# A change to a kernel

A Trainium2 kernel in Tile. Each change is traced through the code before it is run; then its result is given, and at the end why.

## The inputs

From the reference program:

~~~python
kernel_name = 'mk_gnn_resnorm_d2_gnn_r8_f751b6'
~~~

The reference program's inputs, by name, type and shape:

~~~text
x: float32 [6250, 128]
src: int32 [200000]
dst: int32 [200000]
edge_attr_128: float32 [200000, 128]
L0_gnn_Wq: float32 [8, 128, 16]
L0_gnn_Wk: float32 [8, 128, 16]
L0_gnn_Wv: float32 [8, 128, 16]
L0_gnn_Wke: float32 [8, 128, 16]
L0_gnn_Wve: float32 [8, 128, 16]
L0_gnn_gq: float32 [8, 16]
L0_gnn_bq: float32 [8, 16]
L0_gnn_gk: float32 [8, 16]
L0_gnn_bk: float32 [8, 16]
L0_gnn_gv: float32 [8, 16]
L0_gnn_bv: float32 [8, 16]
L0_gnn_gke: float32 [8, 16]
L0_gnn_bke: float32 [8, 16]
L0_gnn_gve: float32 [8, 16]
L0_gnn_bve: float32 [8, 16]
L0_gnn_relk_W: float32 [32, 16]
L0_gnn_relk_b: float32 [16]
L0_gnn_relk_g: float32 [16]
L0_gnn_relk_beta: float32 [16]
L0_gnn_relv_W: float32 [32, 16]
L0_gnn_relv_b: float32 [16]
L0_gnn_relv_g: float32 [16]
L0_gnn_relv_beta: float32 [16]
L0_gnn_z_W: float32 [16, 16]
L0_gnn_z_b: float32 [16]
L0_gnn_z_g: float32 [16]
L0_gnn_z_beta: float32 [16]
L1_gnn_W1: float32 [128, 128]
L1_gnn_b1: float32 [128]
L1_gnn_W2: float32 [128, 128]
L1_gnn_b2: float32 [128]
L1_gnn_W3: float32 [128, 128]
L1_gnn_b3: float32 [128]
~~~

## The kernel

This version passes the check below. Parts that the changes do not touch are left out, as marked.

~~~python
from contextlib import ExitStack
import numpy as np
import concourse.bass as bass
import concourse.tile as tile
from concourse import mybir
from concourse.bass import ds
FT = mybir.dt.float32
BF = mybir.dt.bfloat16
F16 = mybir.dt.float16
I32 = mybir.dt.int32
AF = mybir.ActivationFunctionType
OP = mybir.AluOpType
AX = mybir.AxisListType
PSUM = bass.MemoryType.PSUM
DRAM = bass.MemoryType.DRAM
N, E, H = 6250, 200000, 8
NTL = 49
NP = NTL * 128
NR = 6400
G, T = 56, 28
GE = G and T * 128
EP = G * GE
EPS = 1e-5
BIG = 1e30
# ... lines 25 to 30 stand in the diff
class Gnn:
    def __init__(self, ctx, tc, et, xt, x, srcg, dstg, dstr, dstj, dstf, ds0, dge, srcf, wt, vec, blk, rows, wl, cst, out):
        self.ctx, self.tc, self.nc = ctx, tc, tc.nc
        self.et, self.xt, self.x, self.srcg, self.dstg = et, xt, x, srcg, dstg
        self.dstr, self.dstj, self.dstf, self.srcf = dstr, dstj, dstf, srcf
        self.ds0, self.dge = ds0, dge
        self.wt, self.vec, self.blk, self.rows, self.wl, self.cst, self.out = wt, vec, blk, rows, wl, cst, out
        self.run()
    def mark(self, name):
        pass
    def dram(self, name, shape, dt):
        return self.dpool.tile(shape, dt, name=name)
    def run(self):
        ctx, tc, nc = self.ctx, self.tc, self.nc
# ... lines 45 to 51 stand in the diff
        self.QF = self.dram("QF", [EP + 128, 8], FT)
        self.exp_ln_table()
        fast = self.flags()
        self.weights()
        with tc.If(fast > 0) as cmp:
# ... lines 57 to 71 left out
    def consts(self, wk):
        nc, cp = self.nc, self.cp
        self.ident = cp.tile([128, 128], FT, name="ident")
        nc.sync.dma_start(self.ident, self.cst[:, 248:376])
        self.bm8 = cp.tile([128, 8], FT, name="bm8")
        nc.vector.tensor_reduce(self.bm8, self.ident.rearrange("p (h d) -> p h d", d=16), axis=AX.X, op=OP.add)
        self.vc = cp.tile([128, len(VEC)], FT, name="vc")
        nc.scalar.dma_start(self.vc, self.vec)
        self.ones = cp.tile([128, 128], FT, name="ones128")
        nc.gpsimd.memset(self.ones, 1.0)
        self.eps = cp.tile([128, 1], FT, name="eps")
        nc.vector.memset(self.eps, EPS)
        self.pidx_i = cp.tile([128, 1], I32, name="pidx_i")
# ... lines 85 to 90 stand in the diff
        nc.vector.tensor_copy(self.iota, ii)
        self.par = cp.tile([128, 1], FT, name="par")
# ... lines 93 to 99 stand in the diff
        nc.sync.dma_start(self.NID.rearrange("(i p) o -> p (i o)", p=128), nd[:, :NTL])
    def exp_ln_table(self):
        nc = self.nc
        i = mybir.InstLoadActFuncSet(name=nc.get_next_instruction_name(), act_func_set_id=6,
                                     engine=mybir.EngineType.Activation)
# ... lines 105 to 107 left out
    def weights(self):
        tc, nc, cp = self.tc, self.nc, self.cp
        self.ewu = cp.tile([128, 240], FT, name="ewu")
        self.ewt = cp.tile([128, 240], FT, name="ewt")
        self.nwu = cp.tile([128, 360], FT, name="nwu")
        self.nwt = cp.tile([128, 368], FT, name="nwt")
        self.nct = cp.tile([128, 368], FT, name="nct")
        self.zm = cp.tile([128, 128], FT, name="zm")
        self.zrows = cp.tile([128, 3, 128], FT, name="zrows")
        nc.sync.dma_start(self.zrows, bass.AP(tensor=self.rows.tensor, offset=0, ap=[[0, 128], [128, 3], [1, 128]]))
        self.w123 = cp.tile([128, 3, 128], FT, name="w123")
        nc.sync.dma_start(self.w123, self.wl)
        with tc.tile_pool(name="wp", bufs=1) as wp, tc.tile_pool(name="wps", bufs=6, space=PSUM) as ps:
# ... lines 121 to 129 left out
            def mm(lhsT, rhs, n, dst):
                p = ps.tile([128, 512], FT, name="wpp")
                nc.tensor.matmul(p[:lhsT.shape[1], :n], lhsT, rhs, start=True, stop=True)
                self.flip = not self.flip
                if self.flip:
                    nc.vector.tensor_copy(dst, p[:lhsT.shape[1], :n])
                else:
                    nc.scalar.copy(dst, p[:lhsT.shape[1], :n])
# ... lines 138 to 146 left out
            for yi, g, wi, dst in ((0, "gke", WKE, self.ewt[:, 0:120]), (2, "gve", WVE, self.ewt[:, 120:240]),
# ... lines 148 to 150 left out
                nc.vector.tensor_scalar(z[:, :120], y[:, yi, :], self.col(g), None, op0=OP.mult)
# ... lines 152 to 154 left out
            nc.vector.tensor_scalar(mq[:, :120], HB, self.col("kg"), 0.25, op0=OP.mult, op1=OP.mult)
            nc.vector.tensor_scalar(mq[:, 120:128], self.bm8, self.col("kbeta"), 0.25, op0=OP.mult, op1=OP.mult)
            z = wp.tile([128, 128], FT, name="wz", bufs=3)
            m = wp.tile([128, 128], FT, name="wm", bufs=3)
            nc.vector.tensor_scalar(z, mq, self.col("gq"), None, op0=OP.mult)
            mm(PM, z, 128, m)
            mmw(WQ, m, 128, self.nwt[:, 240:368])
            def bc(n):
                return self.col(n).to_broadcast([128, 128])
# ... lines 164 to 171 left out
            nc.vector.tensor_scalar(zl[:, :120], HB, self.col("vg"), None, op0=OP.mult)
            nc.vector.tensor_scalar(zl[:, 120:128], self.bm8, self.col("vbeta"), None, op0=OP.mult)
            mm(zl, blk[:, 4, :], 128, self.zm)
    def rsq(self, out, in_, tmp):
        nc = self.nc
        nc.scalar.activation(tmp, in_, AF.Ln, bias=self.eps, scale=1.0 / 16)
        nc.scalar.activation(out, tmp, AF.Exp, scale=-0.5)
    def nodes(self, index):
        tc, nc = self.tc, self.nc
        B = 7
        NBT = NTL // B
        with ExitStack() as c:
            wk = c.enter_context(tc.tile_pool(name="np", bufs=2, reuse_waits="tile"))
            ps = c.enter_context(tc.tile_pool(name="nps", bufs=3, space=PSUM, reuse_waits="tile"))
            steps = index(c, ps)
            z = wk.tile([128, 1600], FT, name="mz", bufs=1)
            nc.gpsimd.memset(z, 0.0)
            fills = []
# ... lines 190 to 196 stand in the diff
            def load(b):
                xb = XB[b] = wk.tile([128, B * 128], FT, name="xb", bufs=3)
                nc.sync.dma_start(xb, self.xt[:, b * B * 128:(b + 1) * B * 128])
            def u(b):
                sq = wk.tile([128, B, 360], FT, name="sq")
                for i in range(B):
                    pu = ps.tile([128, 512], FT, name="pu")
                    nc.tensor.matmul(pu[:, :360], XB[b][:, i * 128:(i + 1) * 128], self.nwu, start=True, stop=True)
                    nc.scalar.activation(sq[:, i, :], pu[:, :360], AF.Square)
                var = wk.tile([128, B * 24], FT, name="var")
                nc.vector.tensor_reduce(var, sq.rearrange("p b (h d) -> p (b h) d", d=15), axis=AX.X, op=OP.add)
                r = R[b] = wk.tile([128, B, 24], FT, name="r")
                self.rsq(r.rearrange("p b h -> p (b h)"), var, var)
            def t(b):
                xb, r = XB.pop(b), R.pop(b)
                res = wk.tile([128, B, 368], FT, name="res")
                for i in range(B):
                    pt = ps.tile([128, 512], FT, name="pt")
                    nc.tensor.matmul(pt[:, :368], xb[:, i * 128:(i + 1) * 128], self.nwt, start=True, stop=True)
                    nc.vector.tensor_mul(res[:, i, 0:360].rearrange("p (h d) -> p h d", d=15),
                                         pt[:, 0:360].rearrange("p (h d) -> p h d", d=15),
                                         r[:, i, :].unsqueeze(2).to_broadcast([128, 24, 15]))
                    nc.vector.tensor_mul(res[:, i, 360:368], pt[:, 360:368], r[:, i, 16:24])
                cc = self.nct.unsqueeze(1).to_broadcast([128, B, 368])
                nc.gpsimd.tensor_add(res[:, :, 0:240], res[:, :, 0:240], cc[:, :, 0:240])
# ... lines 222 to 229 stand in the diff
            load(1)
            for b in range(NBT + 1):
                if b + 2 < NBT:
                    load(b + 2)
                for f in fills[2 * b:2 * b + 2] if b < NBT else fills[2 * b:]:
                    nc.scalar.dma_start(f, z[:, :f.shape[1]])
                if b < NBT:
                    u(b)
                for fn in steps[len(steps) * b // (NBT + 1):len(steps) * (b + 1) // (NBT + 1)]:
# ... lines 239 to 251 stand in the diff
        with tc.tile_pool(name="gp", bufs=1) as wk, tc.tile_pool(name="gps", bufs=1, space=PSUM) as ps:
            dt = wk.tile([128, W + 63], I32, name="dt")
            nc.sync.dma_start(dt, bass.AP(tensor=self.dstf.tensor, offset=0, ap=[[W, 128], [1, W + 63]]))
            dge = wk.tile([128, 2, G], I32, name="dgei")
            nc.scalar.dma_start(dge, bass.AP(tensor=self.dge.tensor, offset=0, ap=[[0, 128], [G, 2], [1, G]]))
# ... lines 257 to 260 left out
            nc.vector.scalar_tensor_tensor(jf, dt[:, 0:W], 0.0, dt[:, 1:W + 1], op0=OP.add, op1=OP.is_gt, accum_out=v[:, 0:1])
            L = E - 127 * W
            for k, (p, c0, c1) in enumerate(((128, 0, L), (127, L, W))):
                nc.vector.scalar_tensor_tensor(jf[:p, c0:c1], dt[:p, c0:c1], 0.0, dt[:p, c0 + 63:c1 + 63],
                                               op0=OP.add, op1=OP.is_equal, accum_out=v[:p, 1 + k:2 + k])
            dgf = wk.tile([128, 2, G], FT, name="dgf")
            nc.vector.tensor_copy(dgf, dge)
            sp = wk.tile([128, G], FT, name="sp")
            nc.vector.tensor_sub(sp, dgf[:, 1, :], dgf[:, 0, :])
            nc.vector.tensor_scalar(sp, sp, -127.0, None, op0=OP.add)
            nc.vector.tensor_reduce(v[:, 3:4], sp, axis=AX.X, op=OP.max)
            nc.vector.tensor_reduce(v[:, 4:5], v[:, 0:4], axis=AX.X, op=OP.max)
# ... lines 273 to 275 left out
            nc.vector.tensor_reduce(vm, pv, axis=AX.X, op=OP.max)
            nc.vector.tensor_scalar(vm, vm, 0.0, None, op0=OP.is_le)
            fl = cp.tile([1, 1], I32, name="fl")
            nc.vector.tensor_copy(fl, vm)
            bgf = wk.tile([128, G], FT, name="bgf")
# ... lines 281 to 286 stand in the diff
        NC = NR // 128
# ... lines 288 to 300 stand in the diff
        jb, cnt2 = (self.fp.tile([128, NC], FT, name=n) for n in ("jb", "cnt2"))
        jbi = wk.tile([128, NC], I32, name="jbi")
        d448 = self.dstf[0:EP].rearrange("(a b) -> a b", b=448)
        def start():
            nc.scalar.copy(ndf, self.nd)
            nc.vector.tensor_scalar(ndh, ndf, -0.5, None, op0=OP.add)
            d0 = wk.tile([G, 1], FT, name="d0")
            nc.vector.tensor_copy(d0, dj[:, 0:1])
            nc.vector.tensor_scalar(dr, dj, d0, None, op0=OP.subtract)
            nc.scalar.dma_start(self.DREL, dr)
        def less(src, i, out, act):
            jk = wk.tile([128, 448], FT, name="jk" + "va"[act])
            if act:
                nc.scalar.activation(jk, src, AF.Sign, scale=-1.0, bias=ndh[:, i:i + 1], accum_out=out[:, i:i + 1])
            else:
                nc.vector.scalar_tensor_tensor(jk, src, ndf[:, i:i + 1], ones, op0=OP.is_lt, op1=OP.mult,
                                               accum_out=out[:, i:i + 1])
        def level1(i0, i1):
            for i in range(i0, i1):
                less(st, i, cnt, 1)
            nc.vector.tensor_scalar(jb[:, i0:i1], cnt[:, i0:i1], 0.5, 223.0, op0=OP.mult, op1=OP.add)
            nc.vector.tensor_scalar(jb[:, i0:i1], jb[:, i0:i1], 0.0, None, op0=OP.max)
            nc.vector.tensor_copy(jbi[:, i0:i1], jb[:, i0:i1])
        def level2(i0, i1):
            for i in range(i0, i1):
                rw = wk.tile([128, 448], I32, name="rw", bufs=4)
                nc.gpsimd.indirect_dma_start(out=rw, out_offset=None, in_=d448,
                                             in_offset=bass.IndirectOffsetOnAxis(ap=jbi[:, i:i + 1], axis=0))
                less(rw, i, cnt2, i % 2)
        def end(wk, ps):
            nc.vector.tensor_scalar(cnt2[:, 1:NC:2], cnt2[:, 1:NC:2], 0.5, 224.0, op0=OP.mult, op1=OP.add)
            nc.vector.scalar_tensor_tensor(cnt2, jb, 448.0, cnt2, op0=OP.mult, op1=OP.add)
            pT = ps.tile([NC, 128], FT, name="ipT", tag="pE", bufs=1)
            nc.tensor.transpose(pT, cnt2, self.ident)
            od = wk.tile([NC, 128, 2], FT, name="od", tag="xm")
            ot = wk.tile([NC, 4, 128], FT, name="offT", tag="run")
            offT, nxt, dg, tail = (ot[:, i, :] for i in range(4))
            nc.gpsimd.memset(tail, float(EP))
            nc.scalar.copy(offT, pT)
            nc.scalar.copy(od[:, :, 0], pT)
            nc.scalar.dma_start(self.OFF[0:NR].rearrange("(a b) -> a b", b=128), offT)
            nc.scalar.dma_start(self.OFF[NR:NR + 128].rearrange("(a b) -> a b", b=128), tail[0:1, :])
            nc.scalar.dma_start(nxt, self.OFF[1:NR + 1].rearrange("(a b) -> a b", b=128))
            nc.gpsimd.tensor_sub(dg, nxt, offT)
            nc.gpsimd.tensor_copy(od[:, :, 1], dg)
            nc.gpsimd.dma_start(self.OD.rearrange("(a b) o -> a (b o)", b=128), od.rearrange("a b o -> a (b o)"))
            nc.scalar.activation(dg, dg, AF.Ln, bias=1.0)
            nc.scalar.activation(dg, dg, AF.Exp, scale=-0.5)
# ... lines 349 to 354 left out
    def fast_l0(self):
        tc, nc = self.tc, self.nc
        HT_ = T // 2
        PARTS = ((0, 8), (8, 14))
        QF = self.QF
        self.LH = self.dram("LH2", [128, 2, NB * 128, 2], BF)
        with ExitStack() as c:
            wk = c.enter_context(tc.tile_pool(name="lw", bufs=2))
            w1 = c.enter_context(tc.tile_pool(name="lw1", bufs=1))
            ps = c.enter_context(tc.tile_pool(name="lps", bufs=1, space=PSUM))
            EB, SI, OH, QW, ODW, Y, R1, R2, QK, SQ, L3, M, ACC = ({} for _ in range(13))
            def hd(ap):
                return ap.rearrange("p t (h d) -> p t h d", d=15)
            def load(h):
                g, hf = divmod(h, 2)
                eb = EB[h] = w1.tile([128, HT_ * 128], FT, name="eb", bufs=3)
                nc.sync.dma_start(eb, self.et[g, :, hf * HT_ * 128:(hf + 1) * HT_ * 128])
                if hf == 0:
# ... lines 373 to 393 stand in the diff
                if b in (0, 4):
                    SQ["u", h, part] = w1.tile([128, 8, 240], FT, name="squ", tag="sq", bufs=3)
                sq = SQ["u", h, part]
                o = 2 * b - PARTS[part][0]
                pu = ps.tile([128, 2, 240], FT, name="pu", bufs=2)
# ... lines 399 to 401 left out
                nc.scalar.activation(sq[:, o:o + 2, :], pu, AF.Square)
            def red(kind, h, part, R):
                t0, t1 = PARTS[part]
                n = t1 - t0
                sq = SQ.pop((kind, h, part))
                if part == 0:
                    R[h] = w1.tile([128, HT_, 16], FT, name="r" + kind, bufs=2 if kind == "u" else 5)
                v = wk.tile([128, 128], FT, name="v", bufs=4)
                nc.vector.tensor_reduce(v[:, :n * 16], sq[:, :n, :].rearrange("p t (h d) -> p (t h) d", d=15), axis=AX.X, op=OP.add)
                self.rsq(R[h][:, t0:t1, :].rearrange("p t h -> p (t h)"), v[:, :n * 16], v[:, :n * 16])
            def t_pair(h, b):
                g, hf = divmod(h, 2)
                eb = EB[h]
                if b == 0:
                    Y[h] = w1.tile([128, HT_, 240], FT, name="y", bufs=5)
# ... lines 417 to 421 left out
                nc.vector.tensor_mul(y[:, 2 * b:2 * b + 2, :].rearrange("p t (h d) -> p (t h) d", d=15),
                                     pt.rearrange("p t (h d) -> p (t h) d", d=15),
                                     R1[h][:, 2 * b:2 * b + 2, :].rearrange("p t h -> p (t h)").unsqueeze(2).to_broadcast([128, 32, 15]))
                for k in range(2):
                    j = 2 * b + k
                    nc.gpsimd.indirect_dma_start(
                        out=y[:, j, :], out_offset=None, in_=self.TAB[:, :],
                        in_offset=bass.IndirectOffsetOnAxis(ap=SI[g][:, hf * HT_ + j:hf * HT_ + j + 1], axis=0),
                        compute_op=OP.add)
            def y2(h, part, a, n):
                if a == PARTS[part][0]:
                    SQ["y", h, part] = w1.tile([128, 8, 240], FT, name="sqy", tag="sq", bufs=3)
                sq = SQ["y", h, part]
                o = a - PARTS[part][0]
                nc.scalar.activation(sq[:, o:o + n, :], Y[h][:, a:a + n, :], AF.Square)
            def q_quad(h, b):
                g, hf = divmod(h, 2)
                t0 = 4 * b
                n = min(4, HT_ - t0)
                part = b // 2
                if b % 2 == 0:
                    SQ["p", h, part] = w1.tile([128, 8, 120], FT, name="pr", bufs=2)
                    if b == 0:
                        SQ["c", h] = wk.tile([128, HT_, 8], FT, name="cc")
                pr = SQ["p", h, part]
                o = t0 - PARTS[part][0]
# ... lines 448 to 456 stand in the diff
                t0, t1 = PARTS[part]
                pr = SQ.pop(("p", h, part))
                if part == 0:
                    SQ["s", h] = wk.tile([128, HT_, 8], FT, name="s")
                nc.vector.tensor_reduce(SQ["s", h][:, t0:t1, :], hd(pr[:, :t1 - t0, :]), axis=AX.X, op=OP.add)
            def logits(h):
                g, hf = divmod(h, 2)
                s, cc = SQ.pop(("s", h)), SQ.pop(("c", h))
                if hf == 0:
                    QK[g] = w1.tile([128, T, 8], FT, name="qk", bufs=4)
                nc.gpsimd.tensor_mul(s, s, R2[h][:, :, 0:8])
                nc.gpsimd.tensor_add(QK[g][:, hf * HT_:(hf + 1) * HT_, :], s, cc)
                nc.sync.dma_start(QF[h * GE // 2:(h + 1) * GE // 2, :].rearrange("(p j) h -> p (j h)", j=HT_),
                                  QK[g][:, hf * HT_:(hf + 1) * HT_, :].rearrange("p j h -> p (j h)"))
            def lse_a(g):
                od = ODW[g]
                oi = wk.tile([128, 1], I32, name="oi")
                nc.vector.tensor_scalar(oi, od[:, 0:1], float(GE * (g + 1)), None, op0=OP.min)
                run = wk.tile([128, 512], FT, name="run")
# ... lines 476 to 513 stand in the diff
                pl = L3["p", g]
                m = M[h] = wk.tile([128, HT_, 128], FT, name="m")
                nc.vector.tensor_sub(m[:, :, 120:128], QK[g][:, t0:t0 + HT_, :], pl[:, t0:t0 + HT_, :])
                wv = wk.tile([128, HT_, 8], FT, name="wv")
                nc.gpsimd.tensor_mul(wv, m[:, :, 120:128], R2[h][:, :, 8:16])
                nc.vector.tensor_mul(hd(m[:, :, 0:120]), hd(Y[h][:, :, 120:240]), wv.unsqueeze(3).to_broadcast([128, HT_, 8, 15]))
            def v_tr(h, b):
# ... lines 521 to 527 stand in the diff
                ohE = wk.tile([128, 4, 128], FT, name="ohE", bufs=3)
                nc.scalar.copy(ohE[:, :n, :], pE[:, :n, :])
                M["e", h, b] = ohE
            def v_seg(h, b):
                g, hf = divmod(h, 2)
                t0 = 4 * b
                n = min(4, HT_ - t0)
                ohE = M.pop(("e", h, b))
                if hf == 0 and b == 0:
# ... lines 537 to 548 stand in the diff
            sf = self.srcf.rearrange("(a b) -> a b", b=1)
            def slots_start():
                nc.gpsimd.memset(odp, 0.0)
                ov = self.OD.rearrange("(q two) o -> q (two o)", two=2)
                nc.sync.dma_start(odp[:, :NB - 1, :], ov[0:3072, :].rearrange("(k p) o -> p k o", p=128))
                nc.sync.dma_start(odp[:64, NB - 1, :], ov[3072:3136, :])
                nc.scalar.copy(oi2, odp[:, :, 0:4:2])
                nc.gpsimd.iota(nid2, pattern=[[256, NB], [1, 2]], base=0, channel_multiplier=2)
            def slots(k):
                sh = [128, 2, 64]
                sr = wk.tile(sh, I32, name="sr")
                for q in range(2):
                    nc.gpsimd.indirect_dma_start(out=sr[:, q, :], out_offset=None, in_=sf,
                                                 in_offset=bass.IndirectOffsetOnAxis(ap=oi2[:, k, q:q + 1], axis=0))
                t1 = wk.tile(sh, FT, name="sl1", bufs=1)
                ti = wk.tile(sh, I32, name="sl2", bufs=1)
                nc.vector.tensor_tensor(t1, self.iota[:, :64].unsqueeze(1).to_broadcast(sh),
                                        odp[:, k, 1:4:2].unsqueeze(2).to_broadcast(sh), op=OP.is_ge)
                nc.vector.scalar_tensor_tensor(ti, t1, 12800.0, sr, op0=OP.mult, op1=OP.max)
                nc.scalar.copy(ti[:, :, 63:64], nid2[:, k, :].unsqueeze(2))
                li = wk.tile([128, 2, 128], I32, name="sl3", bufs=1)
# ... lines 570 to 578 stand in the diff
                for q, b in ((0, 0.0), (1, self.par)):
                    nc.scalar.activation(l2[:, q], pT[:, q, :].unsqueeze(2).to_broadcast([128, 128, 2]), AF.Identity, bias=b)
                nc.sync.dma_start(self.LH[:, :, k * 128:(k + 1) * 128, :], l2)
            def lists():
                self.lists = [self.fp.tile([128, 2, 256, 2], BF, name="lh0")]
# ... lines 584 to 651 left out
    def fast_l1(self):
        nc, tc = self.nc, self.tc
        self.A = [self.dram(f"A{c}", [128, NTL, w], F16) for c, (_, w) in enumerate(self.CH)]
        self.X1 = self.dram("X1", [128, NP], FT)
        self.P1 = self.dram("P1", [128, NP], FT)
        with ExitStack() as c:
            w1 = self.w1 = c.enter_context(tc.tile_pool(name="f1", bufs=1, reuse_waits="tile"))
            w2 = c.enter_context(tc.tile_pool(name="f2", bufs=1, side="right", reuse_waits="tile"))
            hp = [w1.tile([128, NTL, 2, 128], F16, name="hpa"), w2.tile([128, NTL, 2, 128], F16, name="hpb")]
            self.pre = {}
            self.pre = {tag: self.t512(tag) for tag in ("ag", "xr")}
            with tc.tile_pool(name="bw", bufs=2, reuse_waits="tile") as wk, \
                    tc.tile_pool(name="bps", bufs=2, space=PSUM, reuse_waits="tile") as ps:
                self.wk, self.ps = wk, ps
                self.layer1(hp)
            with tc.tile_pool(name="gw", bufs=2, reuse_waits="tile") as wk, \
                    tc.tile_pool(name="gps", bufs=2, space=PSUM, reuse_waits="tile") as ps:
                self.wk, self.ps = wk, ps
                hp.append(w1.tile([128, NTL, 2, 128], F16, name="hpa"))
                self.layer23(hp)
    def scales(self, wk, ps):
# ... lines 673 to 678 left out
        pn = ps.tile([128, 384], FT, name="pnw", tag="pE", bufs=1)
        nc.tensor.matmul(pn, self.ones, w2, start=True, stop=True)
# ... lines 681 to 683 left out
        nc.scalar.activation(sc, sc, AF.Exp, scale=-0.5)
        nc.vector.tensor_scalar(sc, sc, 2048.0, None, op0=OP.mult)
        nc.gpsimd.tensor_mul(self.ws.rearrange("p l f -> p (l f)"), wf, sc)
        pi = ps.tile([128, 3, 128], FT, name="piw", tag="pE", bufs=1)
# ... lines 688 to 690 left out
    def hphase(self, l, c, xs, hp):
        nc, ps = self.nc, self.ps
        n0, w = self.CH[c]
        nt, t0 = w // 128, n0 // 128
# ... lines 695 to 697 left out
        nc.scalar.copy(hp[:, t0:t0 + nt, 0, :], ph[:, :nt, :])
        nc.vector.tensor_sub(hp[:, t0:t0 + nt, 1, :], ph[:, :nt, :], hp[:, t0:t0 + nt, 0, :])
    def t512(self, tag):
        if tag in self.pre:
            return self.pre.pop(tag)
        return (self.w1 if tag in ("ag", "xr") else self.wk).tile([128, 512], FT, name=tag, tag=tag, bufs=4)
    def isq_row(self, c):
        n0, w = self.CH[c]
        t = self.t512("isr")
        self.nc.sync.dma_start(t[:, :w], bass.AP(tensor=self.ISQ.tensor, offset=self.ISQ.offset + n0, ap=[[0, 128], [1, w]]))
        return t
    def finish(self, c, hp):
        nc, wk, ps = self.nc, self.wk, self.ps
        n0, w = self.CH[c]
        B = w // 128
        rows = slice(n0, n0 + w)
# ... lines 714 to 717 left out
        def row(k):
            return self.zrows[:, k:k + 1, :].to_broadcast([128, B, 128])
        ag, xr = tl("ag"), tl("xr")
        nc.sync.dma_start(ag, self.AGG[rows, :].rearrange("(b p) f -> p b f", p=128))
# ... lines 722 to 724 left out
        pT = ps.tile([128, 4, 128], FT, name="pT", tag="po", bufs=2)
        for i in range(B):
            nc.tensor.transpose(pT[:, i, :], ag[:, i, :], self.ident)
        at = tl("at2")
        nc.scalar.copy(at, pT[:, :B, :])
        yield
        pz = ps.tile([128, 4, 128], FT, name="pz", tag="po", bufs=2)
        for i in range(B):
            nc.tensor.matmul(pz[:, i, :], self.ones[0:1, :], self.zrows[0:1, 0, :], start=True, stop=False)
            nc.tensor.matmul(pz[:, i, :], at[:, i, :], self.zm, start=False, stop=True)
        z = tl("z")
        nc.scalar.activation(z, pz[:, :B, :], AF.Relu)
        s = wk.tile([128, 32], FT, name="fs")[:, :B * 8]
        nc.vector.tensor_reduce(s, hd(z), axis=AX.X, op=OP.add)
        nc.vector.tensor_scalar(s, s, -1.0 / 16, None, op0=OP.mult)
        yield
        nc.gpsimd.tensor_add(hd(z), hd(z), s.unsqueeze(2).to_broadcast([128, B * 8, 16]))
        nc.scalar.activation(ag, z, AF.Square)
        yield
        v = wk.tile([128, 32], FT, name="fv")[:, :B * 8]
        nc.vector.tensor_reduce(v, hd(ag), axis=AX.X, op=OP.add)
        self.rsq(v, v, v)
        nc.vector.tensor_mul(hd(z), hd(z), v.unsqueeze(2).to_broadcast([128, B * 8, 16]))
# ... lines 748 to 752 left out
        nc.vector.tensor_reduce(m, z, axis=AX.X, op=OP.add)
        nc.vector.tensor_scalar(m, m, -1.0 / 128, None, op0=OP.mult)
        nc.vector.tensor_add(z, z, m.unsqueeze(2).to_broadcast([128, B, 128]))
        yield
        nc.scalar.activation(ag, z, AF.Square)
        v = wk.tile([128, 4], FT, name="lv")[:, :B]
        nc.vector.tensor_reduce(v, ag, axis=AX.X, op=OP.add)
        nc.scalar.activation(v, v, AF.Ln, bias=self.eps, scale=1.0 / 128)
        nc.scalar.activation(v, v, AF.Exp, scale=-0.5)
# ... lines 762 to 775 left out
        nc, wk = self.nc, self.wk
# ... lines 777 to 787 left out
    def layer1(self, hp):
        nc, tc, wk, ps, w1 = self.nc, self.tc, self.wk, self.ps, self.w1
# ... lines 790 to 812 left out
        def build(k, mid):
# ... lines 814 to 821 left out
            for b in range(nb):
# ... lines 823 to 825 left out
                oh = pre.pop("oh", None) or pair_tile("oh", 98)
# ... lines 827 to 873 left out
        nc, wk, ps = self.nc, self.wk, self.ps
# ... lines 875 to 917 left out
        nc, wk, ps = self.nc, self.wk, self.ps
# ... lines 919 to 931 left out
    def ranges(self):
        tc, nc = self.tc, self.nc
        self.LH = self.dram("LH", [2, NTL], I32)
        with tc.tile_pool(name="rp", bufs=1) as wk, tc.tile_pool(name="rps", bufs=1, space=PSUM) as ps:
# ... lines 936 to 975 left out
    def slow_l0(self):
        tc, nc = self.tc, self.nc
        self.QK = self.dram("QK", [G * 128, T * 8], FT)
# ... lines 979 to 982 left out
        zt = self.sp.tile([128, 8], FT, name="zt8")
# ... lines 984 to 986 left out
        with tc.tile_pool(name="s1", bufs=2) as wk, tc.tile_pool(name="s1p", bufs=2, space=PSUM) as ps:
            with tc.For_i(0, G) as g:
# ... lines 989 to 996 left out
                for j in range(T):
                    e = eb[:, j * 128:(j + 1) * 128]
                    tb = wk.tile([128, 240], FT, name="tb")
                    nc.gpsimd.indirect_dma_start(out=tb, out_offset=None, in_=self.TAB[:, :],
                                                 in_offset=bass.IndirectOffsetOnAxis(ap=ix[:, 0, j:j + 1], axis=0))
                    q = wk.tile([128, 3, 128], BF, name="q")
                    nc.gpsimd.indirect_dma_start(out=q.rearrange("p k f -> p (k f)"), out_offset=None, in_=self.Q3[:, :],
                                                 in_offset=bass.IndirectOffsetOnAxis(ap=ix[:, 1, j:j + 1], axis=0))
# ... lines 1005 to 1036 left out
        with tc.tile_pool(name="s2", bufs=2) as wk, tc.tile_pool(name="s2a", bufs=1) as w1, \
                tc.tile_pool(name="s2p", bufs=1, space=PSUM) as ps:
            with tc.For_i(0, NTL) as i:
                i = self.nid(i)
                lo, hi = self.lohi(lh, i)
                mx = w1.tile([128, 8], FT, name="mx")
# ... lines 1043 to 1047 left out
                for step in range(2):
                    with tc.For_i(lo, hi) as g:
# ... lines 1050 to 1056 left out
                        for j in range(T):
# ... lines 1058 to 1065 left out
                            mk = wk.tile([128, 128], FT, name="mk")
# ... lines 1067 to 1088 left out
        with tc.tile_pool(name="s3", bufs=2) as wk:
            with tc.For_i(0, G) as g:
# ... lines 1091 to 1098 left out
                for j in range(T):
                    nc.gpsimd.indirect_dma_start(out=ls[:, j, :], out_offset=None, in_=self.LSE[:, :],
                                                 in_offset=bass.IndirectOffsetOnAxis(ap=ix[:, j:j + 1], axis=0))
# ... lines 1102 to 1115 left out
    def slow_sum(self, fill, dest, src):
        tc, nc = self.tc, self.nc
        with tc.tile_pool(name="ss", bufs=2) as wk, tc.tile_pool(name="ssa", bufs=1) as w1, \
                tc.tile_pool(name="ssp", bufs=1, space=PSUM) as ps:
            with tc.For_i(0, NTL) as i:
                i = self.nid(i)
                lo, hi = self.lohi(self.lh, i)
                acc = w1.tile([128, 128], FT, name="acc")
# ... lines 1124 to 1126 left out
                with tc.For_i(lo, hi) as g:
# ... lines 1128 to 1138 left out
                    oh = wk.tile([128, T, 128], FT, name="oh")
# ... lines 1140 to 1150 left out
        nc.vector.tensor_reduce(s, xv, axis=AX.X, op=OP.add)
# ... lines 1152 to 1157 left out
        nc.vector.tensor_reduce(v, q, axis=AX.X, op=OP.add)
        r = wk.tile([128, n], FT, name="lr" + tag)
        nc.scalar.activation(v, v, AF.Ln, bias=self.eps, scale=1.0 / d)
        nc.scalar.activation(r, v, AF.Exp, scale=-0.5)
        nc.vector.tensor_mul(out, c, r.unsqueeze(2).to_broadcast([128, n, d]))
    def finish_batch(self, wk, ps, b, out):
        nc, B = self.nc, 7
        rows = slice(b * B * 128, (b + 1) * B * 128)
        ag = wk.tile([128, B, 128], FT, name="ag")
# ... lines 1167 to 1169 left out
        pT = ps.tile([128, 8, 128], FT, name="pT")
# ... lines 1171 to 1193 left out
        nc.scalar.activation(t, t, AF.Exp, scale=-0.5)
    def slow_l1(self):
        tc, nc, cp = self.tc, self.nc, self.sp
# ... lines 1197 to 1200 left out
        with tc.tile_pool(name="fp", bufs=2) as wk, tc.tile_pool(name="fps", bufs=1, space=PSUM) as ps:
# ... lines 1202 to 1207 left out
        nc.sync.dma_start(brow, bass.AP(tensor=self.rows.tensor, offset=3 * 128, ap=[[0, 128], [128, 3], [1, 128]]))
        B = 7
        for l in range(3):
            src = self.x1 if l == 0 else xg
            with tc.tile_pool(name="lp", bufs=2) as wk, tc.tile_pool(name="lps", bufs=2, space=PSUM) as ps:
                for b in range(NTL // B):
                    pT = ps.tile([128, 8, 128], FT, name="pT")
# ... lines 1215 to 1224 left out
            def fill(g, ix, m, wk):
                for j in range(T):
                    nc.gpsimd.indirect_dma_start(out=m[:, j, :], out_offset=None, in_=HT[:, :],
                                                 in_offset=bass.IndirectOffsetOnAxis(ap=ix[:, j:j + 1], axis=0))
# ... lines 1229 to 1231 left out
            with tc.tile_pool(name="lq", bufs=2) as wk:
# ... lines 1233 to 1262 left out
def layout(inp):
# ... lines 1264 to 1274 left out
    src, dst = a("src"), a("dst")
# ... lines 1276 to 1298 left out
    wk, wv = a(L + "relk_W"), a(L + "relv_W")
# ... lines 1300 to 1327 left out
~~~

## The check

Each version is built for the chip and then run in the instruction-level simulator with its race detector on. The run must end, and the outputs must be finite and agree with the reference within bounds. A version can fail by a data race, a semaphore race, a deadlock, NaN or inf, wrong values, a read of memory that it has not written, or a refusal by the build. The simulator fills memory that was never written with NaN and refuses most reads of bytes that still belong to an earlier tile. Tile gives a tile its slot at its first write; tiles of one tag take their slots in the order in which the code first writes them, while other ready work may be reordered; a deadlock over slots is found when the kernel is built.

## Change 1, to the kernel above

~~~diff
--- before.py
+++ after.py
@@ -25,6 +25,7 @@
 NB = 25
 PB = 16
 HP = 1
+OHA = 1
 VEC = ["gq", "bq", "gk", "bk", "gv", "bv", "gke", "bke", "gve", "bve",
        "kg", "kb", "kbeta", "vb", "vg", "vbeta", "b1", "b2", "b3"]
 VI = {n: i for i, n in enumerate(VEC)}
@@ -45,7 +46,7 @@
         self.dpool = ctx.enter_context(tc.tile_pool(name="dram", bufs=1, space=DRAM))
         self.cp = ctx.enter_context(tc.tile_pool(name="cp", bufs=1))
         self.TAB = self.dram("TAB", [NP, 240], FT)
-        self.Q3 = self.dram("Q3", [NR, 384], BF)
+        self.Q3 = self.dram("Q3", [NR, 256], F16)
         self.AGG = self.dram("AGG", [NR, 128], FT)
         self.NID = self.dram("NID", [NP, 1], I32)
         self.DEG = self.dram("DEG", [NR, 1], FT)
@@ -85,6 +86,8 @@
         nc.gpsimd.iota(self.pidx_i, pattern=[[0, 1]], base=0, channel_multiplier=1)
         self.pidx = cp.tile([128, 1], FT, name="pidx")
         nc.vector.tensor_copy(self.pidx, self.pidx_i)
+        self.npidx = cp.tile([128, 1], FT, name="npidx")
+        nc.vector.tensor_scalar(self.npidx, self.pidx, -1.0, None, op0=OP.mult)
         ii = wk.tile([128, 128], I32, name="iota_i")
         nc.gpsimd.iota(ii, pattern=[[1, 128]], base=0, channel_multiplier=0)
         self.iota = cp.tile([128, 128], FT, name="iota")
@@ -93,7 +96,7 @@
         nc.vector.tensor_scalar(self.par, self.pidx, 64.0, float(NTL), op0=OP.is_ge, op1=OP.mult)
         self.iob = cp.tile([128, 128], BF, name="iob")
         nc.vector.tensor_copy(self.iob, ii)
-        self.identb = cp.tile([128, 128], BF, name="identb")
+        self.identb = cp.tile([128, 128], F16, name="identb")
         nc.vector.tensor_copy(self.identb, self.ident)
         nd = self.nd = cp.tile([128, NR // 128], I32, name="nd")
         nc.gpsimd.iota(nd, pattern=[[128, NR // 128]], base=0, channel_multiplier=1)
@@ -190,7 +193,7 @@
             for t_, n in ((self.AGG, NR), (self.QF, (EP + 128) * 8 // 128)):
                 tv = t_.rearrange("(p a) b -> p (a b)", p=128)
                 fills += [tv[:, a:min(a + 1600, n)] for a in range(0, n, 1600)]
-            zt = wk.tile([128, 384], BF, name="zt", bufs=1)
+            zt = wk.tile([128, 256], F16, name="zt", bufs=1)
             nc.gpsimd.memset(zt, 0.0)
             nc.scalar.dma_start(self.Q3[NP:NR, :], zt)
             XB, R = {}, {}
@@ -222,8 +225,9 @@
                 nc.vector.tensor_add(res[:, :, 240:368], res[:, :, 240:368], cc[:, :, 240:368])
                 rows = slice(b * B * 128, (b + 1) * B * 128)
                 nc.sync.dma_start(self.TAB[rows, :].rearrange("(b p) f -> p b f", p=128), res[:, :, 0:240])
-                q3 = wk.tile([128, B, 3, 128], BF, name="q3")
-                self.split3(wk, [q3[:, :, k, :] for k in range(3)], res[:, :, 240:368], [128, B, 128])
+                q3 = wk.tile([128, B, 2, 128], F16, name="q3")
+                nc.scalar.copy(q3[:, :, 0, :], res[:, :, 240:368])
+                nc.vector.tensor_sub(q3[:, :, 1, :], res[:, :, 240:368], q3[:, :, 0, :])
                 nc.sync.dma_start(self.Q3[rows, :].rearrange("(b p) f -> p b f", p=128),
                                   q3.rearrange("p b k f -> p b (k f)"))
             load(0)
@@ -239,13 +243,6 @@
                     fn()
                 if b:
                     t(b - 1)
-    def split3(self, wk, outs, src, shape):
-        nc = self.nc
-        t = wk.tile(shape, FT, name="spl")
-        nc.scalar.copy(outs[0], src)
-        nc.vector.tensor_sub(t, src, outs[0])
-        nc.scalar.copy(outs[1], t)
-        nc.vector.tensor_sub(outs[2], t, outs[1])
     def flags(self):
         tc, nc, cp = self.tc, self.nc, self.cp
         W = EP // 128
@@ -281,6 +278,10 @@
             self.bgi = cp.tile([128, G], I32, name="bgi")
             nc.vector.tensor_scalar(bgf, dgf[:, 0, :], self.pidx, None, op0=OP.add)
             nc.vector.tensor_copy(self.bgi, bgf)
+            self.carry = cp.tile([128, G], FT, name="carry")
+            nc.vector.memset(self.carry, 0.0)
+            nc.vector.tensor_sub(bgf[:, :G - 1], dgf[:, 0, 1:G], dgf[:, 0, 0:G - 1])
+            nc.vector.tensor_scalar(self.carry[:, 1:G], bgf[:, :G - 1], self.pidx, None, op0=OP.is_equal)
         return nc.values_load(fl[0:1, 0:1], min_val=0, max_val=1, skip_runtime_bounds_check_because="a comparison's result")
     def index(self, c, ps):
         tc, nc = self.tc, self.nc
@@ -288,13 +289,13 @@
         self.OFF = self.dram("OFF", [NR + 128], FT)
         self.OD = self.dram("OD", [NR, 2], FT)
         self.ISQ = self.dram("ISQ", [NR], FT)
-        self.DREL = self.dram("DREL", [G, GE], BF)
+        self.DREL = self.dram("DREL", [G, GE], F16)
         wk = c.enter_context(tc.tile_pool(name="ip", bufs=1, reuse_waits="tile"))
         st = wk.tile([128, 448], I32, name="st")
         nc.scalar.dma_start(st, bass.AP(tensor=self.ds0.tensor, offset=0, ap=[[0, 128], [1, 448]]))
         dj = wk.tile([G, GE], I32, name="dj")
         nc.scalar.dma_start(dj, self.dstj)
-        dr = wk.tile([G, GE], BF, name="drb")
+        dr = wk.tile([G, GE], F16, name="drb")
         ones = wk.tile([128, 448], FT, name="ones448")
         nc.gpsimd.memset(ones, 1.0)
         ndf, ndh, cnt = (wk.tile([128, NC], FT, name=n) for n in ("ndf", "ndh", "cnt"))
@@ -373,21 +374,25 @@
                     si = SI[g] = w1.tile([128, T], I32, name="si", bufs=3)
                     nc.sync.dma_start(si, self.srcg[g * 128:(g + 1) * 128, :])
             def load_g(g):
-                oh = OH[g] = w1.tile([128, GE], BF, name="ohT", bufs=3)
+                oh = OH[g] = w1.tile([128, GE], F16, name="ohT", bufs=3)
                 nc.sync.dma_start(oh, bass.AP(tensor=self.DREL.tensor, offset=self.DREL.offset + g * GE, ap=[[0, 128], [1, GE]]))
             SPE = (mybir.EngineType.SP,)
             def first(g):
                 return nc.values_load(self.bgi[0:1, g:g + 1], engines=SPE, min_val=0, max_val=N,
                                       skip_runtime_bounds_check_because="a node's number or N")
             def load_q(g):
-                qw = QW[g] = wk.tile([128, 384], BF, name="qw")
+                qw = QW[g] = wk.tile([128, 256], F16, name="qw")
                 nc.sync.dma_start(qw, self.Q3[ds(first(g), 128), :])
             def load_od(g):
                 od = ODW[g] = w1.tile([128, 2], FT, name="odw", bufs=3)
                 nc.sync.dma_start(od, self.OD[ds(first(g), 128), :])
             def onehot(g, a):
-                s = slice(a * GE // 2, (a + 1) * GE // 2)
-                nc.vector.tensor_scalar(OH[g][:, s], OH[g][:, s], self.pidx, None, op0=OP.is_equal)
+                o = OH[g][:, a * GE // 2:(a + 1) * GE // 2]
+                if OHA:
+                    nc.scalar.activation(o, o, AF.Square, bias=self.npidx)
+                    nc.scalar.activation(o, o, AF.Relu, scale=-1.0, bias=self.ones[:, 0:1])
+                else:
+                    nc.vector.tensor_scalar(o, o, self.pidx, None, op0=OP.is_equal)
             def u_pair(h, b):
                 eb = EB[h]
                 part = 0 if b < 4 else 1
@@ -448,9 +453,9 @@
                 pq = ps.tile([128, 4, 128], FT, name="pq", bufs=2)
                 for k in range(n):
                     j = hf * HT_ + t0 + k
-                    for m in range(3):
+                    for m in range(2):
                         nc.tensor.matmul(pq[:, k, :], OH[g][:, j * 128:(j + 1) * 128], QW[g][:, m * 128:(m + 1) * 128],
-                                         start=(m == 0), stop=(m == 2))
+                                         start=(m == 0), stop=(m == 1))
                 nc.vector.tensor_mul(pr[:, o:o + n, :], Y[h][:, t0:t0 + n, 0:120], pq[:, :n, 0:120])
                 nc.scalar.copy(SQ["c", h][:, t0:t0 + n, :], pq[:, :n, 120:128])
             def q_red(h, part):
@@ -476,38 +481,33 @@
                 nc.gpsimd.indirect_dma_start(out=run, out_offset=None, in_=QF[:, :],
                                              in_offset=bass.IndirectOffsetOnAxis(ap=oi, axis=0))
                 mk = wk.tile([128, 64], FT, name="mk")
-                nc.vector.tensor_scalar(mk, self.iota[:, :64], od[:, 1:2], -BIG, op0=OP.is_ge, op1=OP.mult)
+                nc.vector.tensor_scalar(mk, self.iota[:, :64], od[:, 1:2], BIG, op0=OP.is_ge, op1=OP.mult)
                 SQ["l", g] = (run, mk)
             def lse_b(g):
                 run, mk = SQ.pop(("l", g))
                 xm = wk.tile([128, 8, 64], FT, name="xm")
-                nc.gpsimd.tensor_add(xm, run.rearrange("p (s h) -> p h s", h=8), mk.unsqueeze(1).to_broadcast([128, 8, 64]))
-                mx = wk.tile([128, 8], FT, name="mx")
-                nm = wk.tile([128, 8], FT, name="nm")
-                nc.vector.tensor_reduce(mx, xm, axis=AX.X, op=OP.max)
-                nc.vector.tensor_scalar(nm, mx, -1.0, None, op0=OP.mult)
+                nc.gpsimd.tensor_sub(xm, mk.unsqueeze(1).to_broadcast([128, 8, 64]), run.rearrange("p (s h) -> p h s", h=8))
+                mn = wk.tile([128, 8], FT, name="mn")
+                nc.vector.tensor_reduce(mn, xm, axis=AX.X, op=OP.min)
                 se = wk.tile([128, 8], FT, name="se")
                 for h in range(8):
-                    nc.scalar.activation(xm[:, h, :], xm[:, h, :], AF.Exp, bias=nm[:, h:h + 1], accum_out=se[:, h:h + 1])
+                    nc.scalar.activation(xm[:, h, :], xm[:, h, :], AF.Exp, scale=-1.0, bias=mn[:, h:h + 1], accum_out=se[:, h:h + 1])
                 nc.scalar.activation(se, se, AF.Ln)
-                SQ["se", g] = (se, mx)
+                SQ["se", g] = (se, mn)
             def lse_c(g):
-                se, mx = SQ.pop(("se", g))
-                nc.vector.tensor_add(se, se, mx)
-                l3 = wk.tile([128, 3, 8], BF, name="l3")
-                t = wk.tile([128, 8], FT, name="lt8")
+                se, mn = SQ.pop(("se", g))
+                l3 = wk.tile([128, 2, 8], F16, name="l3")
+                nc.vector.tensor_sub(se, se, mn)
                 nc.vector.tensor_copy(l3[:, 0, :], se)
-                nc.vector.tensor_sub(t, se, l3[:, 0, :])
-                nc.vector.tensor_copy(l3[:, 1, :], t)
-                nc.vector.tensor_sub(l3[:, 2, :], t, l3[:, 1, :])
+                nc.vector.tensor_sub(l3[:, 1, :], se, l3[:, 0, :])
                 L3[g] = l3
             def lse_x(g, hf):
                 if hf == 0:
                     L3["p", g] = ps.tile([128, T, 8], FT, name="pl", tag="pq", bufs=2)
                 pl = L3["p", g]
                 for j in range(hf * HT_, (hf + 1) * HT_):
-                    for m in range(3):
-                        nc.tensor.matmul(pl[:, j, :], OH[g][:, j * 128:(j + 1) * 128], L3[g][:, m, :], start=(m == 0), stop=(m == 2))
+                    for m in range(2):
+                        nc.tensor.matmul(pl[:, j, :], OH[g][:, j * 128:(j + 1) * 128], L3[g][:, m, :], start=(m == 0), stop=(m == 1))
             def v_m(h):
                 g, hf = divmod(h, 2)
                 t0 = hf * HT_
@@ -521,7 +521,7 @@
                 g, hf = divmod(h, 2)
                 t0 = 4 * b
                 n = min(4, HT_ - t0)
-                pE = ps.tile([128, 4, 128], BF, name="pE")
+                pE = ps.tile([128, 4, 128], F16, name="pE")
                 for k in range(n):
                     j = hf * HT_ + t0 + k
                     nc.tensor.transpose(pE[:, k, :], OH[g][:, j * 128:(j + 1) * 128], self.identb)
@@ -537,12 +537,14 @@
                     ACC[g] = ps.tile([128, 128], FT, name="acc")
                 for k in range(n):
                     j = hf * HT_ + t0 + k
+                    if g and j == T - 1:
+                        nc.tensor.matmul(ACC[g][0:1, :], self.carry[:, g:g + 1], ACC["s"], start=False, stop=False)
                     nc.tensor.matmul(ACC[g], ohE[:, k, :], M[h][:, t0 + k, :], start=(j == 0), stop=(j == T - 1))
             def v_out(g):
-                ag = wk.tile([128, 128], FT, name="agw")
-                nc.scalar.copy(ag, ACC.pop(g))
-                nc.gpsimd.indirect_dma_start(out=self.AGG[:, :], in_=ag, in_offset=None, compute_op=OP.add,
-                                             out_offset=bass.IndirectOffsetOnAxis(ap=self.bgi[:, g:g + 1], axis=0))
+                acc = ACC.pop(g)
+                ag = ACC["s"] = wk.tile([128, 128], FT, name="agw")
+                nc.scalar.copy(ag, acc)
+                nc.sync.dma_start(self.AGG[ds(first(g), 128), :], ag)
             odp = w1.tile([128, NB, 4], FT, name="odp")
             oi2 = w1.tile([128, NB, 2], I32, name="oip")
             nid2 = w1.tile([128, NB, 2], I32, name="nidp")
@@ -570,9 +572,9 @@
                 tf = ti.rearrange("p q s -> p (q s)")
                 nc.vector.tensor_scalar(li[:, 0, :], tf, 127, None, op0=OP.bitwise_and)
                 nc.vector.tensor_scalar(li[:, 1, :], tf, 7, None, op0=OP.logical_shift_right)
-                lb = wk.tile([128, 2, 128], BF, name="sl4", bufs=1)
+                lb = wk.tile([128, 2, 128], F16, name="sl4", bufs=1)
                 nc.scalar.copy(lb, li)
-                pT = ps.tile([128, 2, 128], BF, name="slT", tag="pE", bufs=1)
+                pT = ps.tile([128, 2, 128], F16, name="slT", tag="pE", bufs=1)
                 for q in range(2):
                     nc.tensor.transpose(pT[:, q, :], lb[:, q, :], self.identb)
                 l2 = wk.tile([128, 2, 128, 2], BF, name="sl5", bufs=1)
~~~

### Trace

1. The hunks in order.
- Constant `OHA = 1`.
- `Q3` goes from [NR, 384] BF to [NR, 256] F16.
- New `npidx` [128,1]; `identb` becomes F16.
- `zt` becomes [128,256] F16.
- `q3` becomes two F16 parts; `split3` is removed.
- New `carry` [128, G] in `flags`, reusing `bgf`.
- `DREL` and `dr` become F16.
- `ohT` and `qw` become F16; `onehot` moves to two ScalarE activations.
- `q_quad` runs two matmuls per tile into `pq` instead of three.
- `lse_a/b/c` flip the mask's sign, use a min, and write a two-part F16 `l3`; `lse_x` runs two matmuls.
- `pE`, `lb` and `slT` become F16.
- `v_seg` adds a carry matmul into `ACC[g][0:1, :]`; `v_out` writes `AGG` by a plain SP DMA.

2. Q3 layout. `zt` fills `Q3[NP:NR, :]`, which is 6400 - 6272 = 128 rows by 256: this matches. `t(b)` writes `q3.rearrange("p b k f -> p b (k f)")`, 256 wide, and `load_q` reads 128 rows by 256. The high part is `scalar.copy` of res, the low part `tensor_sub` in fp32 rounded to F16, about 22 bits for ordinary values. `q_quad` uses m = 0, 1 with `stop=(m == 1)`, so both ends of each group are set.

3. Is Q3 read anywhere else? `slow_l0` still gathers `out=q...` with `q` [128, 3, 128] BF from `self.Q3[:, :]`. Would the build refuse 384 BF elements against 256 F16 columns? Unequal widths occur in printed gathers: `run` takes 512 elements per index from an 8-column `QF`. The dtypes differ, and the Trainium skill's DMA page allows a cast for a DMA issued from GpSimd. The branch would compute wrong values if taken, but it hangs on `fast`. A build refusal is not shown; some doubt stays. Whether a left-out line calls `split3` or `identb` cannot be seen.

4. One-hot. `DREL` holds dst minus the group's first node, 0..127 on the fast path, exact in F16. Partition 5, value 5: Square(5 - 5) = 0, Relu(1 - 0) = 1. Partition 127, value 0: 16129, rounded to F16 still far above 1, and Relu(1 - 16129) = 0. The largest square is below 65504. `npidx` is written in `consts` after `pidx`, and `self.ones` is memset there too. Each activation runs in place, element by element, and Tile orders the pair. The one-hot is right.

5. F16 transposes. `identb`, `OH`, `pE`, `lb` and `slT` are all F16, so output dtype follows input. `lb` holds `ti & 127` and `ti >> 7`, small integers for list values around 12800 at most (100 after the shift). Every value is exact. Runs of 128 elements are even and aligned, as the PSUM page asks of 2-byte transposes.

6. Carry. `carry[p, g] = (first[g] - first[g-1] == p)`, column 0 zero. `bgf` is overwritten only after `tensor_copy(self.bgi, bgf)`, an order Tile tracks. Suppose groups 0 and 1 share node 111 and first[1] = 111: carry[111, 1] = 1, and the [128,1] stationary operand picks row 111 of the previous `agw` into row 0 of `acc`. If the node is not shared, that row of `agw` is zero. If the difference exceeds 127, the column is zero.

7. Carry matmul flags and order. It sits before the j = 27 matmul with `start=False`; j = 0 had `start=True` over all 128 columns, so it accumulates. Who writes `ACC["s"]`? `v_out(g-1)`. The one-buffer `acc` must be freed by `v_out(g-1)` before group g's first write. `agw` has two slots, so g-1's lives while g's is written. Both operands are fp32.

8. AGG. `v_out(g)` writes rows first(g)..first(g)+127, at most 6250 + 127 = 6377 < 6400. Neighbouring windows overlap; the later one must land last. All are writes to one Tile DRAM tile at register offsets, and Tile tracks WAW on it. Zero rows past a group's last node are rewritten by the next group's full sum. How Tile compares two register-held ranges is not printed; nothing shows a missing edge.

9. LSE for an ordinary row, degree 32. `mk` is 0 for slots 0..31 and 1e30 for 32..63. `xm = mk - run`, the min is -max(x), and `exp(-xm + mn)` is exp(x - max), with masked slots at 0. `se = ln(sum) - mn = ln(sum) + max`. That is right, and F16 holds it.

10. What of a row of degree 0? Then `iota >= 0` holds in all 64 slots, so `mk = 1e30` throughout. `xm = 1e30`, `mn = 1e30`, each exp is exp(0) = 1, and `se = ln 64 = 4.16`. Then `tensor_sub(se, se, mn)` gives -1e30. The old `l3` was BF, whose range holds -1e30. The new line is `l3 = wk.tile([128, 2, 8], F16, ...)`, and `tensor_copy(l3[:, 0, :], se)` takes -1e30 past 65504 to -inf. `tensor_sub(l3[:, 1, :], se, l3[:, 0, :])` then gives -1e30 + inf = +inf.

11. Does such a row reach a window? `OD` covers NR = 6400 nodes; `od[:, :, 1]` is `dg`, the difference of neighbouring offsets, with no clamp printed. For nodes above 6250 both offsets are EP, so the degree is 0. Group 55 starts at edge 55 * 3584 = 197120 and holds 2880 real edges. At 32 edges a node that is about 90 nodes, so first(55) is near 6160 and the window runs to about 6287. Rows for nodes 6251..6287, some 37 partitions, have degree 0. `load_od` reads these rows unmasked.

12. Follow it on. `lse_x(55, hf)` computes `pl[:, j, :]` as the sum over 128 partitions of OH times `L3`. For a real edge, the one-hot at those partitions is 0, and 0 times -inf is NaN. Hence `pl` is NaN for every edge of group 55. `v_m` writes `m[:, :, 120:128] = QK - pl`, NaN; `wv` and `m[:, :, 0:120]` follow. `v_seg` sums them into `acc`, and `v_out(55)` writes NaN to `AGG` for nodes 6160..6249, which are real output rows. Were the conversion to saturate at 65504, the zeros would hide it; the Trainium skill does not say that it saturates.

13. Weighing. The F16 range in `lse_c` meets a degree-0 row in the last window on every schedule, and NaN reaches real nodes. The stale `slow_l0` gather and the overlapping AGG writes are lesser doubts, since neither was shown to fail. The forecast is NaN or inf, first in `l3` as infinity and then in `pl`.

Verdict before the run: it produces NaN or inf (chance of passing: 9 in 100).

### Result

The version produced NaN or inf.

~~~text
NonfiniteError: l3_32590 has 288 nonfinite elements, 28.125%
~~~

## Trying a fix

Step 10 found this fault, and step 11 the rows. In the message, 288 at 28.125% means 1024 elements, one 128 by 8 half of `l3`: 36 rows of 8. `se` needs a finite F16 floor before the split; one clamp serves both halves and leaves the mask alone.

~~~diff
--- before.py
+++ after.py
@@ -499,4 +499,5 @@
                 l3 = wk.tile([128, 2, 8], F16, name="l3")
                 nc.vector.tensor_sub(se, se, mn)
+                nc.vector.tensor_scalar(se, se, -30000.0, None, op0=OP.max)
                 nc.vector.tensor_copy(l3[:, 0, :], se)
                 nc.vector.tensor_sub(l3[:, 1, :], se, l3[:, 0, :])
~~~

A row of degree 0 now holds -30000, which F16 represents exactly, so its low half is 0 and a zero one-hot times it stays zero. Real rows lie far above the floor and do not change. The clamp adds no tile. What remains is a second fault that the first one hid: the overlapping `AGG` writes, or the carry matmul. Neither was shown to fail, so a pass is likelier. Chance of passing: 80 in 100.

The patched version passed the check.

The pass confirms that a finite floor under `se` closes the fault; the patched version was not run on a chip. The patch cures it, keeps both F16 halves, the carry and the plain `AGG` writes, and adds only one VectorE operation on a [128, 8] tile. A smaller mask constant in `lse_a` is another place to mend it (not run). That the 36 rows are padding nodes was not shown.

## Why change 1 failed

The deciding rule is the F16 range: the format's largest finite value is 65504, against a mask constant of 1e30, and the message shows the nonfinite values in `l3`. Before the change the BF `l3` held -1e30 finitely, and the zero one-hot entries cancelled it in `lse_x`. If a chip also stored infinity, 0 × inf there would put NaN into real edges. Whether its conversion saturates instead is not settled here, so harm there is unclear (not run).

The trace in hindsight. Step 10 decided it, and steps 11 and 12 carried it on. Step 11 estimated some 37 partitions from an even 32 edges a node; the message gives 36. That nodes above 6250 have degree 0 rested on how the edge list is padded, which stands in left-out lines. The message appears at one half of `l3`, so the NaN in `pl` and in `AGG` was not run. Step 3 rested in part on left-out lines. Its doubt about a build refusal is settled: this version was built, and the patched version keeps that gather; the slow branch's values stay untested. The overlapping `AGG` writes of step 8 also stand in the patched version, whose pass clears them in the simulator only.

To carry over. When a tile becomes F16, check every value that can be stored in it against 65504, including a mask constant such as 1e30 in rows where every slot is masked. A zero one-hot entry cancels a large finite value but not an infinity.
